# Two-slot pair buffer, four-slot scan state, and extra ordering waits for reused buffers on the Vector and Scalar engines

A Trainium2 kernel in raw Bass, reviewed for correctness before it was run.

## The reference

~~~python
import numpy as np
import jax
import jax.numpy as jnp
def _softmax(x, axis=-1):
    return jax.nn.softmax(x, axis=axis)
def _gelu(x):
    return jax.nn.gelu(x, approximate=True)
def _silu(x):
    return jax.nn.silu(x)
def _sigmoid(x):
    return jax.nn.sigmoid(x)
def _layernorm(x, axis=-1, eps=1e-05):
    m = jnp.mean(x, axis=axis, keepdims=True)
    v = jnp.var(x, axis=axis, keepdims=True)
    return (x - m) / jnp.sqrt(v + eps)
def _scatter_add(tgt, idx, src, axis=0):
    return tgt.at[idx].add(src)
def _segment_sum(src, seg, n):
    return jax.ops.segment_sum(src, seg, n)
kernel_name = 'mk_sandwich_d1_jaxref_r4_e4b3e1'
def setup_inputs(seed: int=0):
    np.random.seed(seed)
    _w = jnp.asarray
    def _L0_attn_setup():
        import jax, jax.numpy as jnp
        import numpy as np
        LN_EPS = 1e-05
        U_T = 1.0
        key = jax.random.key(seed)
        B, L, D, H = (2, 512, 256, 16)
        dk = D // H
        ks = jax.random.split(key, 4)
        x = jax.random.normal(ks[0], (B, L, D), jnp.float32)
        W_qkv = jax.random.normal(ks[1], (3 * D, D), jnp.float32) / np.sqrt(D)
        W_o = jax.random.normal(ks[2], (D, D), jnp.float32) / np.sqrt(D)
        W_LTM = jax.random.normal(ks[3], (H, dk, dk), jnp.float32) * 0.5
        return {'x': x, 'W_qkv': W_qkv, 'W_o': W_o, 'W_LTM': W_LTM, 'V_gs': jnp.zeros((H,), jnp.float32), 'V_T0': jnp.zeros((H,), jnp.float32), 'beta_tau': jnp.ones((H,), jnp.float32), 'beta_gm': jnp.ones((H,), jnp.float32) * 0.1, 'C_ch': jnp.ones((H,), jnp.float32), 'gamma': jnp.ones((H,), jnp.float32) * 0.1, 'alpha_ppd': jnp.ones((1,), jnp.float32), 'IC_threshold': jnp.ones((1,), jnp.float32)}
    _L0_attn_in = _L0_attn_setup()
    def _L0_ffn_setup():
        import jax, jax.numpy as jnp
        import numpy as np
        import math
        BETA = 0.9
        THRESHOLD = 1.0
        NUM_STEPS = 5
        ALPHA = 2.0
        @jax.custom_vjp
        def spike_fn(u):
            return (u > 0).astype(u.dtype)
        def _spike_fwd(u):
            return (spike_fn(u), u)
        def _spike_bwd(u, g):
            s = jnp.pi / 2.0 * ALPHA * u
            return (g * (ALPHA / 2.0) / (1.0 + s * s),)
        spike_fn.defvjp(_spike_fwd, _spike_bwd)
        key = jax.random.key(seed)
        k1, k2, k3 = jax.random.split(key, 3)
        n_embd = 256
        x = jax.random.normal(k1, (4, 512, n_embd), dtype=jnp.float32)
        W_fc = jax.random.normal(k2, (4 * n_embd, n_embd), dtype=jnp.float32) / math.sqrt(n_embd)
        W_proj = jax.random.normal(k3, (n_embd, 4 * n_embd), dtype=jnp.float32) / math.sqrt(4 * n_embd)
        return {'x': x, 'W_fc': W_fc, 'W_proj': W_proj}
    _L0_ffn_in = _L0_ffn_setup()
    _d = {'L0_attn_x': _L0_attn_in['x'], 'L0_attn_W_qkv': _L0_attn_in['W_qkv'], 'L0_attn_W_o': _L0_attn_in['W_o'], 'L0_attn_W_LTM': _L0_attn_in['W_LTM'], 'L0_attn_V_gs': _L0_attn_in['V_gs'], 'L0_attn_V_T0': _L0_attn_in['V_T0'], 'L0_attn_beta_tau': _L0_attn_in['beta_tau'], 'L0_attn_beta_gm': _L0_attn_in['beta_gm'], 'L0_attn_C_ch': _L0_attn_in['C_ch'], 'L0_attn_gamma': _L0_attn_in['gamma'], 'L0_attn_alpha_ppd': _L0_attn_in['alpha_ppd'], 'L0_attn_IC_threshold': _L0_attn_in['IC_threshold'], 'L0_ffn_W_fc': _L0_ffn_in['W_fc'], 'L0_ffn_W_proj': _L0_ffn_in['W_proj']}
    _x0 = _d['L0_attn_x']
    _d['L0_attn_x'] = jax.random.normal(jax.random.fold_in(jax.random.key(seed), 1), (8, 512, 256), dtype=_x0.dtype)
    del _x0
    return _d
def reference(L0_attn_x, L0_attn_W_qkv, L0_attn_W_o, L0_attn_W_LTM, L0_attn_V_gs, L0_attn_V_T0, L0_attn_beta_tau, L0_attn_beta_gm, L0_attn_C_ch, L0_attn_gamma, L0_attn_alpha_ppd, L0_attn_IC_threshold, L0_ffn_W_fc, L0_ffn_W_proj):
    def _L0_attn_ref(x, W_qkv, W_o, W_LTM, V_gs, V_T0, beta_tau, beta_gm, C_ch, gamma, alpha_ppd, IC_threshold):
        import jax, jax.numpy as jnp
        import numpy as np
        LN_EPS = 1e-05
        U_T = 1.0
        B, L, D = x.shape
        H, dk, _ = W_LTM.shape
        qkv = (x @ W_qkv.T).reshape(B, L, 3, H, dk)
        q, k, v = (qkv[:, :, 0], qkv[:, :, 1], qkv[:, :, 2])
        mu = k.mean(-1, keepdims=True)
        var = ((k - mu) ** 2).mean(-1, keepdims=True)
        k = (k - mu) / jnp.sqrt(var + LN_EPS)
        V_norm = (V_gs[:, None, None] - V_T0[:, None, None] + W_LTM) / U_T
        sp = jax.nn.softplus(V_norm)
        g_ch = beta_tau[:, None, None] * sp
        retention = jnp.exp(-g_ch / C_ch[:, None, None])
        G = beta_gm[:, None, None] * sp * jax.nn.sigmoid(V_norm)
        sign_mask = jnp.tanh(alpha_ppd * (g_ch - IC_threshold))
        coef = gamma[:, None, None] * sign_mask * G
        qL = jnp.moveaxis(q, 1, 0)
        kL = jnp.moveaxis(k, 1, 0)
        vL = jnp.moveaxis(v, 1, 0)
        def step(F, qkv_t):
            q_t, k_t, v_t = qkv_t
            hebbian = jnp.einsum('bhd,bhe->bhde', v_t, k_t)
            F = retention * F + coef * hebbian
            y_t = jnp.einsum('bhde,bhe->bhd', W_LTM + F, q_t)
            return (F, y_t)
        F0 = jnp.zeros((B, H, dk, dk), x.dtype)
        _, yL = jax.lax.scan(step, F0, (qL, kL, vL))
        y = jnp.moveaxis(yL, 0, 1).reshape(B, L, D)
        return y @ W_o.T
    def _L0_ffn_ref(x, W_fc, W_proj):
        import jax, jax.numpy as jnp
        import numpy as np
        import math
        BETA = 0.9
        THRESHOLD = 1.0
        NUM_STEPS = 5
        ALPHA = 2.0
        @jax.custom_vjp
        def spike_fn(u):
            return (u > 0).astype(u.dtype)
        def _spike_fwd(u):
            return (spike_fn(u), u)
        def _spike_bwd(u, g):
            s = jnp.pi / 2.0 * ALPHA * u
            return (g * (ALPHA / 2.0) / (1.0 + s * s),)
        spike_fn.defvjp(_spike_fwd, _spike_bwd)
        h = jnp.square(jax.nn.relu(jnp.einsum('bsd,fd->bsf', x, W_fc)))
        y = jnp.einsum('bsf,df->bsd', h, W_proj)
        def step(mem, _):
            reset = jax.lax.stop_gradient(spike_fn(mem - THRESHOLD))
            mem_new = BETA * mem + y - reset * THRESHOLD
            spk = spike_fn(mem_new - THRESHOLD)
            return (mem_new, spk)
        mem0 = jnp.zeros_like(y)
        _, spks = jax.lax.scan(step, mem0, None, length=NUM_STEPS)
        return jnp.sum(spks, axis=0) / NUM_STEPS
    x = L0_attn_x
    x = x + _layernorm(_L0_attn_ref(_layernorm(x, axis=-1), L0_attn_W_qkv, L0_attn_W_o, L0_attn_W_LTM, L0_attn_V_gs, L0_attn_V_T0, L0_attn_beta_tau, L0_attn_beta_gm, L0_attn_C_ch, L0_attn_gamma, L0_attn_alpha_ppd, L0_attn_IC_threshold), axis=-1)
    x = x + _layernorm(_L0_ffn_ref(_layernorm(x, axis=-1), L0_ffn_W_fc, L0_ffn_W_proj), axis=-1)
    return x
_drawn_inputs = setup_inputs
def setup_inputs(seed=0):
    import zlib
    import numpy as np
    out = dict(_drawn_inputs(seed))
    spreads = {'L0_attn_V_gs': (0.0, 2.0),
     'L0_attn_V_T0': (0.0, 2.0),
     'L0_attn_beta_tau': (1.0, 0.6),
     'L0_attn_beta_gm': (0.10000000149011612, 0.6),
     'L0_attn_C_ch': (1.0, 0.6),
     'L0_attn_gamma': (0.10000000149011612, 0.6)}
    factors = {}
    for name, (base, spread) in spreads.items():
        noise = np.random.default_rng([zlib.crc32(name.encode()), seed]).standard_normal(out[name].shape)
        drawn = base * np.exp(spread * noise) if base else spread * noise
        out[name] = jnp.asarray(drawn.astype(out[name].dtype))
    for name, factor in factors.items():
        out[name] = (out[name] * factor).astype(out[name].dtype)
    return out
~~~

## The kernel before

This version failed with a data race:

~~~text
RaceCondition: Single-core race (core 0)
WRITE(pair) without proper synchronization with prior op READ(pair) which is DVE instruction #87, but this WRITE is only synchronized with DVE instructions through #86.
Prior Instruction I-2098 : DVE TensorScalarPtr wait:S[pair_done]>=1 out=[dt.float32@state_set+1:[[1542, 128], [1, 256]]] in=[dt.float32@ret2_set:[[32, 128], [0, 256]], 0, dt.float32@pair_set:[[512, 128], [1, 256]]] op0=AluOpType.mult reverse0=False op1=AluOpType.add reverse1=False apply_transpose=False is_tensor_scalar_addr=False is_scalar_tensor_tensor=True is_tensor_tensor_scan=True negate_second_output=False 
Current Instruction I-2102 : DVE TensorScalarPtr wait:S[hebb_done]>=2 out=[dt.float32@pair_set:[[512, 128], [1, 256]]] in=[dt.float32@hebb_set+1024:[[2048, 128], [1, 256]], dt.float32@ret_set+8:[[32, 128], [1, 1]], dt.float32@hebb_set+1280:[[2048, 128], [1, 256]]] op0=AluOpType.mult reverse0=False op1=AluOpType.add reverse1=False apply_transpose=False is_tensor_scalar_addr=False is_scalar_tensor_tensor=True is_tensor_tensor_scan=False negate_second_output=False  update:S[pair_done]++1
~~~

~~~python
from contextlib import ExitStack
import numpy as np
import concourse.bass as bass
from concourse import mybir
F32 = mybir.dt.float32
ALU = mybir.AluOpType
ACT = mybir.ActivationFunctionType
AX = mybir.AxisListType
B, L, D, H, DK, F = 8, 512, 256, 16, 16, 1024
P = 128
KT = D // P
HALVES = KT
HH = H // HALVES
C = L // 2
TILES = L // P
FT = F // P
GRP = 4
SLOTS = 16
HS = SLOTS // HALVES
NS = 3
NZ = 8
LN_EPS = 1e-5
STEPS, BETA, THRESHOLD = 5, 0.9, 1.0
def spike_count(y):
    mem, spikes = np.float32(0), 0
    for _ in range(STEPS):
        reset = np.float32(mem - np.float32(THRESHOLD) > 0)
        mem = np.float32(np.float32(BETA) * mem + y) - reset * np.float32(THRESHOLD)
        spikes += int(mem - np.float32(THRESHOLD) > 0)
    return spikes
def spike_drives():
    out = []
    for k in range(1, STEPS + 1):
        low, high = np.float32(0), np.float32(2)
        while np.nextafter(low, high, dtype=np.float32) < high:
            mid = np.float32((low + high) / 2)
            low, high = (mid, high) if spike_count(mid) < k else (low, mid)
        out.append(float(low))
    return out
DRIVES = spike_drives()
def step_features(s):
    j = s % HS
    first = j // 2 + 8 * (j % 2)
    return s // HS, (first, first + 4)
def build(nc, x, w_qkv, w_o, w_fc, w_proj, w_ltm, head_params, shared_params, ident, head_mask, pick, out):
    ctx = ExitStack()
    with ctx:
        def sb(name, shape, dt=F32):
            return ctx.enter_context(nc.sbuf_tensor(name, shape, dt))
        def ps(name, shape):
            return ctx.enter_context(nc.psum_tensor(name, shape, F32))
        def sem(name):
            return ctx.enter_context(nc.semaphore(name))
        wqkv_sb = sb("wqkv_sb", [P, KT, 3 * D])
        wo_sb = sb("wo_sb", [P, HALVES, D])
        wfc_sb = sb("wfc_sb", [P, KT, F])
        wproj_sb = sb("wproj_sb", [P, FT, D])
        pick_sb = sb("pick_sb", [P, DK, P])
        ident_sb = sb("ident_sb", [P, P])
        mask_sb = sb("mask_sb", [P, HH])
        mean_sb = sb("mean_sb", [P, HH])
        wt = sb("wt", [P, HALVES * DK])
        hp = sb("hp", [P, 6, HALVES])
        shp = sb("shp", [P, 2])
        vn = sb("vn", [P, HALVES * DK])
        absv, zt, goc, marg, signm, sp_v, t0, t1, t2 = (
            sb(name, [P, HALVES * DK]) for name in "absv zt goc marg signm sp_v t0 t1 t2".split())
        gvt = sb("gvt", [P, HALVES])
        rch = sb("rch", [P, HALVES])
        ret = sb("ret", [P, HALVES * DK])
        ret2 = sb("ret2", [P, HALVES * DK])
        coef = sb("coef", [P, HALVES * DK])
        coefr = sb("coefr", [P, HALVES * DK])
        wblk = sb("wblk", [P, HALVES, DK, HH])
        cblk = sb("cblk", [P, HALVES, DK, HH])
        summer = sb("summer", [P, 2, HALVES, 4, GRP, 4 * HH])
        eps_sb = sb("eps_sb", [P, 2])
        ksum = sb("ksum", [P, KT, H])
        stats = [sb(f"stats{i}", [P, TILES, 6]) for i in range(4)]
        moments = [sb(f"moments{i}", [P, 3, TILES]) for i in range(4)]
        dev = [sb(f"dev{i}", [P, TILES]) for i in range(4)]
        rdev = [sb(f"rdev{i}", [P, TILES]) for i in range(4)]
        nmr = [sb(f"nmr{i}", [P, TILES]) for i in range(4)]
        xa = sb("xa", [P, TILES, D])
        xr = sb("xr", [P, TILES, D])
        xn = sb("xn", [P, TILES, D])
        xt = sb("xt", [P, KT, L])
        kc = sb("kc", [P, L])
        ksq = sb("ksq", [P, L])
        kdev = sb("kdev", [P, TILES * HH])
        krd = sb("krd", [P, TILES * HH])
        krx = sb("krx", [P, TILES * HH, DK])
        kf = sb("kf", [P, HALVES, L])
        qf = sb("qf", [P, HALVES, L])
        vf = sb("vf", [P, HALVES, L])
        qk = sb("qk", [P, HALVES, C])
        dv = sb("dv", [P, HALVES, C])
        hebb = sb("hebb", [P, 2, 2, L])
        pair = sb("pair", [P, 2, C])
        state = sb("state", [P, NS, 2, C + 1])
        prod = sb("prod", [P, NZ, 2, L])
        yt = sb("yt", [P, HALVES, L])
        oo = sb("oo", [P, TILES, D])
        on = sb("on", [P, TILES, D])
        x1 = sb("x1", [P, TILES, D])
        x1k = sb("x1k", [P, TILES, D])
        x1n = sb("x1n", [P, TILES, D])
        x1t = sb("x1t", [P, KT, L])
        hr = sb("hr", [P, 2, L])
        ht = sb("ht", [P, FT, L])
        yf = sb("yf", [P, TILES, D])
        spk = sb("spk", [P, TILES, D])
        sn = sb("sn", [P, TILES, D])
        res = sb("res", [P, TILES, D])
        p_rep = [ps(f"p_rep{i}", [P, 2, L]) for i in range(2)]
        p_y = [ps(f"p_y{i}", [P, L]) for i in range(HALVES)]
        p_a = ps("p_a", [P, L])
        p_c = ps("p_c", [P, L])
        S = {name: sem(name) for name in """
            x_in params_in tables_in weights_in again_in out_done keep_done
            setup_ready setup_exp centred tables_done setup_step
            n1_stats n1_diff n1_var n1_dev n1_step n1_done  xt_turned xt_done
            k_proj k_sq k_var k_dev k_rdev k_spread k_scale k_done  v_proj v_done  q_proj q_done
            qk_done own_sum dv_done
            rep_done hebb_done pair_done state_done prod_done sum_done y_copied y_done
            o_proj o_done n2_stats n2_diff n2_var n2_dev n2_step n2_done x1_done
            n3_stats n3_diff n3_var n3_dev n3_step n3_done  x1_turned x1t_done
            up_done relu_done h_done down_done yf_done
            spike_step n4_stats n4_diff n4_var n4_dev n4_step n4_done res_done""".split()}
        def wait(eng, name, value):
            if not isinstance(value, int) or value > 0:
                eng.wait_ge(S[name], value)
        def run(eng, iteration):
            iteration(0, True, False, False, True)
            iteration(1, True, True, False, True)
            with eng.Fori(2, B - 1) as g:
                iteration(g, True, True, True, True)
            iteration(B - 1, True, True, True, False)
            iteration(B, False, True, True, False)
            iteration(B + 1, False, False, True, False)
        def cols(u):
            at = (u % 2) * C + (u // 2) * P
            return slice(at, at + P)
        def x_tiles(a, b):
            return a[bass.ds(b * L, L), :].rearrange("(c p i) d -> p c i d", c=2, i=2)
        def tiles(t):
            return t[:, :, :].rearrange("p (c i) d -> p c i d", c=2)
        block = ctx.enter_context(nc.Block())
        @block.sync
        def _(sp):
            sp.dma_start(tiles(xa), x_tiles(x, 0)).then_inc(S["x_in"], 16)
            sp.dma_start(ident_sb[:, :], ident).then_inc(S["tables_in"], 16)
            sp.dma_start(wqkv_sb[:, :, :], w_qkv.rearrange("(t p) n -> p t n", p=P)).then_inc(S["tables_in"], 16)
            sp.dma_start(mask_sb[:, :], head_mask).then_inc(S["tables_in"], 16)
            sp.dma_start(wt[:, :], w_ltm).then_inc(S["params_in"], 16)
            sp.dma_start(hp[:, :, :], head_params).then_inc(S["params_in"], 16)
            sp.dma_start(shp[:, :], shared_params).then_inc(S["params_in"], 16)
            sp.dma_start(pick_sb[:, :, :], pick).then_inc(S["weights_in"], 16)
            sp.dma_start(wo_sb[:, :, :], w_o.rearrange("(t p) n -> p t n", p=P)).then_inc(S["weights_in"], 16)
            sp.dma_start(wfc_sb[:, :, :], w_fc.rearrange("(t p) n -> p t n", p=P)).then_inc(S["weights_in"], 16)
            sp.dma_start(wproj_sb[:, :, :], w_proj.rearrange("(t p) n -> p t n", p=P)).then_inc(S["weights_in"], 16)
            def iteration(g, now, before, two_before, after):
                if after:
                    wait(sp, "n1_done", TILES * (g + 1))
                    sp.dma_start(tiles(xa), x_tiles(x, g + 1)).then_inc(S["x_in"], 16)
                if before:
                    wait(sp, "x1_done", g - 1)
                    sp.dma_start(tiles(xr), x_tiles(x, g - 1)).then_inc(S["again_in"], 16)
                if two_before:
                    wait(sp, "res_done", g - 1)
                    sp.dma_start(x_tiles(out, g - 2), tiles(res)).then_inc(S["out_done"], 16)
                if before:
                    wait(sp, "x1_done", g)
                    sp.dma_start(x1k[:, :, :], x1[:, :, :]).then_inc(S["keep_done"], 16)
            run(sp, iteration)
            wait(sp, "out_done", 16 * B)
        @block.tensor
        def _(pe):
            def turn_x(b, t):
                wait(pe, "dv_done", 2 * b - 1)
                wait(pe, "xt_done", KT * b + t)
                wait(pe, "n1_done", TILES * (b + 1))
                for u in range(TILES):
                    last = pe.matmul(p_a[:, cols(u)], xn[:, u, t * P:(t + 1) * P], ident_sb[:, :],
                                     start=True, stop=True)
                last.then_inc(S["xt_turned"], 1)
            def project(b, first_col, done):
                for t in range(KT):
                    last = pe.matmul(p_a[:, :], wqkv_sb[:, t, first_col:first_col + P], xt[:, t, :],
                                     start=(t == 0), stop=(t == KT - 1))
                last.then_inc(S[done], 1)
            def project_k(b, half):
                wait(pe, "xt_done", KT * (b + 1))
                wait(pe, "k_done", 2 * b + half)
                project(b, D + half * P, "k_proj")
            def project_v(b, half):
                wait(pe, "k_dev", 2 * b + half + 1)
                wait(pe, "dv_done", 2 * b)
                project(b, 2 * D + half * P, "v_proj")
            def project_q(b, half):
                wait(pe, "v_done", 2 * b + half + 1)
                project(b, half * P, "q_proj")
            def key_variance(b, half):
                wait(pe, "k_sq", 2 * b + half + 1)
                for u in range(TILES):
                    last = pe.matmul(p_a[:, u * HH:(u + 1) * HH], ksq[:, u * P:(u + 1) * P], mean_sb[:, :],
                                     start=True, stop=True)
                last.then_inc(S["k_var"], 1)
            def key_scale(b, half):
                wait(pe, "k_spread", 2 * b + half + 1)
                wait(pe, "q_done", 2 * b + half + 1)
                for u in range(TILES):
                    scale = krx[:, u * HH:(u + 1) * HH, :].rearrange("p h e -> p (h e)")
                    last = pe.matmul(p_a[:, u * P:(u + 1) * P], scale, ident_sb[:, :], start=True, stop=True)
                last.then_inc(S["k_scale"], 1)
            def own_update(b, half, after):
                wait(pe, "qk_done", 2 * b + half + 1)
                if half == 0:
                    wait(pe, "k_done", 2 * b + 2)
                else:
                    wait(pe, "dv_done", 2 * b + 1)
                    if after:
                        wait(pe, "k_dev", 2 * b + 3)
                pe.matmul(p_a[:, 0:C], cblk[:, half, :, :].rearrange("p d h -> p (d h)"), qk[:, half, :],
                          start=True, stop=True).then_inc(S["own_sum"], 1)
            def replicate(b, s):
                half, features = step_features(s)
                wait(pe, "hebb_done", SLOTS * b + s - 1)
                if s % HS == 0:
                    wait(pe, "v_done", 2 * b + half + 1)
                for i, d in enumerate(features):
                    last = pe.matmul(p_rep[s % 2][:, i, :], pick_sb[:, d, :], vf[:, half, :], start=True, stop=True)
                last.then_inc(S["rep_done"], 1)
            def sums(b, m):
                half, dl = m // 4, m % 4
                if dl == 0:
                    wait(pe, "y_copied", 2 * (b - 1) + half + 1)
                    wait(pe, "q_done", 2 * b + half + 1)
                    pe.matmul(p_y[half][:, :], wblk[:, half, :, :].rearrange("p d h -> p (d h)"), qf[:, half, :],
                              start=True, stop=False, skip_group_check=True)
                wait(pe, "prod_done", SLOTS * b + 2 * m + 2)
                for i in range(2):
                    for grp in range(GRP):
                        s = 2 * m + grp // 2
                        last = pe.matmul(p_y[half][32 * grp:32 * grp + 32, i * C:(i + 1) * C],
                                         summer[:, i, half, dl, grp, :], prod[:, s % NZ, grp % 2, i * C:(i + 1) * C],
                                         start=False, stop=(dl == 3), skip_group_check=True)
                last.then_inc(S["sum_done"], 1)
            def project_out(b, t):
                wait(pe, "relu_done", FT * b)
                wait(pe, "o_done", 2 * b + t)
                wait(pe, "y_done", 2 * (b + 1))
                for i in range(2):
                    for half in range(HALVES):
                        last = pe.matmul(p_c[:, i * D:(i + 1) * D], yt[:, half, cols(2 * t + i)], wo_sb[:, half, :],
                                         start=(half == 0), stop=(half == HALVES - 1))
                last.then_inc(S["o_proj"], 1)
            def turn_x1(b, t):
                wait(pe, "o_done", 2 * (b + 1))
                wait(pe, "yf_done", TILES * b)
                wait(pe, "x1t_done", KT * b + t)
                wait(pe, "n3_done", TILES * (b + 1))
                for u in range(TILES):
                    last = pe.matmul(p_c[:, u * P:(u + 1) * P], x1n[:, u, t * P:(t + 1) * P], ident_sb[:, :],
                                     start=True, stop=True)
                last.then_inc(S["x1_turned"], 1)
            def up(b, f):
                wait(pe, "x1t_done", KT * (b + 1))
                wait(pe, "relu_done", FT * b + f)
                for t in range(KT):
                    last = pe.matmul(p_c[:, :], wfc_sb[:, t, f * P:(f + 1) * P], x1t[:, t, :],
                                     start=(t == 0), stop=(t == KT - 1))
                last.then_inc(S["up_done"], 1)
            def down(b, u, next_too):
                wait(pe, "h_done", FT * (b + 1))
                if next_too:
                    wait(pe, "o_done", 2 * (b + 2))
                wait(pe, "yf_done", TILES * b + u)
                for f in range(FT):
                    last = pe.matmul(p_c[:, 0:D], ht[:, f, u * P:(u + 1) * P], wproj_sb[:, f, :],
                                     start=(f == 0), stop=(f == FT - 1))
                last.then_inc(S["down_done"], 1)
            wait(pe, "tables_in", 48)
            turn_x(0, 0)
            turn_x(0, 1)
            wait(pe, "centred", 2)
            project_k(0, 0)
            key_variance(0, 0)
            project_v(0, 0)
            project_q(0, 0)
            key_scale(0, 0)
            wait(pe, "weights_in", 64)
            replicate(0, 0)
            wait(pe, "tables_done", 1)
            def iteration(g, now, before, two_before, after):
                for s in range(SLOTS):
                    if now and s < SLOTS - 1:
                        replicate(g, s + 1)
                    if now:
                        if s == 0: project_k(g, 1)
                        if s == 1: key_variance(g, 1)
                        if s == 2: project_v(g, 1)
                        if s == 3: project_q(g, 1)
                        if s == 4: key_scale(g, 1)
                        if s == 5: own_update(g, 0, after)
                    if two_before and s < 5:
                        up(g - 2, 3 + s)
                    if before and s == 6:
                        project_out(g - 1, 0)
                        project_out(g - 1, 1)
                    if after:
                        if s == 7: turn_x(g + 1, 0)
                        if s == 7: turn_x(g + 1, 1)
                        if s == 8: project_k(g + 1, 0)
                        if s == 9: key_variance(g + 1, 0)
                    if now and s == 9:
                        own_update(g, 1, after)
                    if after:
                        if s == 10: project_v(g + 1, 0)
                        if s == 11: project_q(g + 1, 0)
                        if s == 13: key_scale(g + 1, 0)
                    if two_before and 7 <= s < 7 + TILES:
                        down(g - 2, s - 7, before)
                    if before and s == 12:
                        turn_x1(g - 1, 0)
                        turn_x1(g - 1, 1)
                    if before and s >= 13:
                        up(g - 1, s - 13)
                    if before and s in (1, 3):
                        sums(g - 1, 6 + s // 2)
                    if now and s >= 5 and s % 2:
                        sums(g, (s - 5) // 2)
                    if after and s == SLOTS - 1:
                        replicate(g + 1, 0)
            run(pe, iteration)
        @block.scalar
        def _(act):
            wait(act, "setup_ready", 1)
            nc.scalar.activation(zt[:, :], absv[:, :], ACT.Exp, scale=-1.0).then_inc(S["setup_exp"], 1)
            wait(act, "setup_ready", 2)
            nc.scalar.activation(ret[:, :], goc[:, :], ACT.Exp, scale=-1.0)
            nc.scalar.activation(signm[:, :], marg[:, :], ACT.Tanh).then_inc(S["setup_exp"], 1)
            def deviation(n, b):
                wait(act, f"n{n}_var", b + 1)
                eps = eps_sb[:, 1:2] if n == 4 else eps_sb[:, 0:1]
                nc.scalar.activation(dev[n - 1][:, :], moments[n - 1][:, 2, :], ACT.Sqrt, bias=eps,
                                     scale=1.0 / D).then_inc(S[f"n{n}_dev"], 1)
            def norm(n, b, src, dst, used, count):
                wait(act, f"n{n}_step", 2 * (b + 1))
                wait(act, used, count)
                for u in range(TILES):
                    nc.scalar.activation(dst[:, u, :], src[:, u, :], ACT.Identity, scale=rdev[n - 1][:, u:u + 1],
                                         bias=nmr[n - 1][:, u:u + 1]).then_inc(S[f"n{n}_done"], 1)
            def copy(src, dst, ready, count, done):
                wait(act, ready, count)
                nc.scalar.copy(dst, src).then_inc(S[done], 1)
            def norm1(b):
                norm(1, b, xa, xn, "xt_turned", KT * b)
            def copy_xt(b):
                for t in range(KT):
                    copy(p_a[:, :], xt[:, t, :], "xt_turned", KT * b + t + 1, "xt_done")
            def square_k(b, half):
                wait(act, "k_proj", 2 * b + half + 1)
                wait(act, "k_done", 2 * b + half)
                nc.scalar.copy(kc[:, :], p_a[:, :])
                nc.scalar.activation(ksq[:, :], p_a[:, :], ACT.Square).then_inc(S["k_sq"], 1)
            def key_deviation(b, half):
                wait(act, "k_var", 2 * b + half + 1)
                nc.scalar.activation(kdev[:, :], p_a[:, 0:TILES * HH], ACT.Sqrt, bias=eps_sb[:, 0:1]).then_inc(
                    S["k_dev"], 1)
            def copy_v(b, half):
                copy(p_a[:, :], vf[:, half, :], "v_proj", 2 * b + half + 1, "v_done")
            def copy_q(b, half):
                wait(act, "prod_done", SLOTS * (b - 1) + HS * (half + 1))
                copy(p_a[:, :], qf[:, half, :], "q_proj", 2 * b + half + 1, "q_done")
            def copy_y(b, half):
                wait(act, "o_proj", 2 * b)
                copy(p_y[half][:, :], yt[:, half, :], "sum_done", HS * b + 4 * (half + 1), "y_copied")
            def copy_o(b, t):
                copy(p_c[:, :], oo[:, 2 * t:2 * t + 2, :].rearrange("p u d -> p (u d)"), "o_proj", 2 * b + t + 1,
                     "o_done")
            def copy_x1t(b):
                for t in range(KT):
                    copy(p_c[:, :], x1t[:, t, :], "x1_turned", KT * b + t + 1, "x1t_done")
            def hidden(b, f):
                wait(act, "up_done", FT * b + f + 1)
                nc.scalar.activation(hr[:, f % 2, :], p_c[:, :], ACT.Relu).then_inc(S["relu_done"], 1)
                wait(act, "relu_done", FT * b + f + 1)
                nc.scalar.activation(ht[:, f, :], hr[:, f % 2, :], ACT.Square).then_inc(S["h_done"], 1)
            def copy_yf(b, u):
                wait(act, "spike_step", STEPS * b)
                copy(p_c[:, 0:D], yf[:, u, :], "down_done", TILES * b + u + 1, "yf_done")
            deviation(1, 0)
            norm1(0)
            copy_xt(0)
            square_k(0, 0)
            key_deviation(0, 0)
            copy_v(0, 0)
            copy_q(0, 0)
            def iteration(g, now, before, two_before, after):
                b, b1, b2 = g + 1, g - 1, g - 2
                for s in range(SLOTS):
                    if now:
                        if s == 0: square_k(g, 1)
                        if s == 1: key_deviation(g, 1)
                        if s == 2: copy_v(g, 1)
                        if s == 3: copy_q(g, 1)
                    if before and s == 4: copy_y(b1, 1)
                    if two_before and s < 5: hidden(b2, 3 + s)
                    if after and s == 4: deviation(1, b)
                    if after and s == 5: norm1(b)
                    if before and s == 6:
                        copy_o(b1, 0)
                        copy_o(b1, 1)
                    if after and s == 7: copy_xt(b)
                    if before and s == 8:
                        deviation(2, b1)
                        norm(2, b1, oo, on, "x1_done", b1)
                    if after and s == 8: square_k(b, 0)
                    if after and s == 9: key_deviation(b, 0)
                    if two_before and 7 <= s < 7 + TILES: copy_yf(b2, s - 7)
                    if after and s == 10: copy_v(b, 0)
                    if before and s == 11:
                        deviation(3, b1)
                        norm(3, b1, x1, x1n, "x1_turned", KT * b1)
                    if after and s == 11: copy_q(b, 0)
                    if now and s == 12: copy_y(g, 0)
                    if before and s == 12: copy_x1t(b1)
                    if two_before and s == 13:
                        deviation(4, b2)
                        norm(4, b2, spk, sn, "res_done", b2)
                    if before and s >= 13: hidden(b1, s - 13)
            run(act, iteration)
        @block.vector
        def _(dve):
            v = nc.vector
            steps = [0]
            def step(ins):
                steps[0] += 1
                ins.then_inc(S["setup_step"], 1)
                dve.wait_ge(S["setup_step"], steps[0])
            def statistics(n, b, src, ready, count):
                wait(dve, ready, count)
                for u in range(TILES):
                    last = v.bn_stats(stats[n - 1][:, u, :], src[:, u, :])
                last.then_inc(S[f"n{n}_stats"], 1)
                wait(dve, f"n{n}_stats", b + 1)
                st, mo = stats[n - 1], moments[n - 1]
                v.tensor_tensor(mo[:, 0, :], st[:, :, 1], st[:, :, 4], ALU.add)
                v.tensor_tensor(mo[:, 1, :], st[:, :, 1], st[:, :, 4], ALU.subtract).then_inc(S[f"n{n}_diff"], 1)
                v.tensor_tensor(mo[:, 2, :], st[:, :, 2], st[:, :, 5], ALU.add).then_inc(S[f"n{n}_diff"], 1)
                wait(dve, f"n{n}_diff", 3 * b + 1)
                v.scalar_tensor_tensor(mo[:, 1, :], mo[:, 1, :], D / 4, mo[:, 1, :], ALU.mult, ALU.mult).then_inc(
                    S[f"n{n}_diff"], 1)
                wait(dve, f"n{n}_diff", 3 * (b + 1))
                v.tensor_tensor(mo[:, 2, :], mo[:, 2, :], mo[:, 1, :], ALU.add).then_inc(S[f"n{n}_var"], 1)
            def scales(n, b):
                wait(dve, f"n{n}_dev", b + 1)
                wait(dve, f"n{n}_done", TILES * b)
                v.reciprocal(rdev[n - 1][:, :], dev[n - 1][:, :]).then_inc(S[f"n{n}_step"], 1)
                wait(dve, f"n{n}_step", 2 * b + 1)
                v.scalar_tensor_tensor(nmr[n - 1][:, :], moments[n - 1][:, 0, :], -0.5, rdev[n - 1][:, :], ALU.mult,
                                       ALU.mult).then_inc(S[f"n{n}_step"], 1)
            def key_reciprocal(b, half):
                wait(dve, "k_dev", 2 * b + half + 1)
                v.reciprocal(krd[:, :], kdev[:, :]).then_inc(S["k_rdev"], 1)
                wait(dve, "k_rdev", 2 * b + half + 1)
                v.tensor_copy(krx[:, :, :], krd[:, :].unsqueeze(2).broadcast_to([P, TILES * HH, DK])).then_inc(
                    S["k_spread"], 1)
            def norm_k(b, half):
                wait(dve, "k_scale", 2 * b + half + 1)
                wait(dve, "qk_done", 2 * (b - 1) + half + 1)
                v.tensor_tensor(kf[:, half, :], p_a[:, :], kc[:, :], ALU.mult).then_inc(S["k_done"], 1)
            def own_value(b, half):
                wait(dve, "own_sum", 2 * b + half + 1)
                v.tensor_tensor(dv[:, half, :], p_a[:, 0:C], vf[:, half, 0:C], ALU.mult).then_inc(S["dv_done"], 1)
            def add_own(b, half):
                wait(dve, "y_copied", 2 * b + half + 1)
                wait(dve, "dv_done", 2 * b + half + 1)
                v.tensor_tensor(yt[:, half, 0:C], yt[:, half, 0:C], dv[:, half, :], ALU.add).then_inc(S["y_done"], 1)
            def hebbian(b, s):
                wait(dve, "rep_done", SLOTS * b + s + 1)
                if s % HS == 0:
                    wait(dve, "k_done", 2 * b + s // HS + 1)
                key = kf[:, s // HS, :].unsqueeze(1).broadcast_to([P, 2, L])
                v.tensor_tensor(hebb[:, s % 2, :, :], p_rep[s % 2][:, :, :], key, ALU.mult).then_inc(
                    S["hebb_done"], 1)
            def pairs(b, s):
                half, features = step_features(s)
                wait(dve, "hebb_done", SLOTS * b + s + 1)
                for i, d in enumerate(features):
                    r = half * DK + d
                    v.scalar_tensor_tensor(pair[:, i, :], hebb[:, s % 2, i, 0:C], ret[:, r:r + 1],
                                           hebb[:, s % 2, i, C:L], ALU.mult, ALU.add).then_inc(S["pair_done"], 1)
            def states(b, s):
                half, features = step_features(s)
                wait(dve, "prod_done", SLOTS * b + s + 1 - NS)
                for i, d in enumerate(features):
                    r = half * DK + d
                    wait(dve, "pair_done", 2 * (SLOTS * b + s) + i + 1)
                    last = v.tensor_tensor_scan(state[:, s % NS, i, 1:C + 1], ret2[:, r:r + 1].broadcast_to([P, C]),
                                                pair[:, i, :], 0.0, ALU.mult, ALU.add)
                last.then_inc(S["state_done"], 1)
            def spikes(b, j):
                if j == 0:
                    wait(dve, "yf_done", TILES * (b + 1))
                    wait(dve, "n4_done", TILES * b)
                    v.tensor_scalar(spk[:, :, :], yf[:, :, :], DRIVES[0], None, ALU.is_gt).then_inc(
                        S["spike_step"], 1)
                else:
                    wait(dve, "spike_step", STEPS * b + j)
                    v.scalar_tensor_tensor(spk[:, :, :], yf[:, :, :], DRIVES[j], spk[:, :, :], ALU.is_gt,
                                           ALU.add).then_inc(S["spike_step"], 1)
            v.memset(eps_sb[:, 0:1], LN_EPS)
            v.memset(eps_sb[:, 1:2], LN_EPS * STEPS ** 2)
            for r in range(NS):
                v.memset(state[:, r, :, 0:1], 0.0)
            step(v.memset(summer[:, :, :, :, :, :], 0.0))
            statistics(1, 0, xa, "x_in", 16)
            wait(dve, "params_in", 48)
            step(v.tensor_tensor(gvt[:, :], hp[:, 0, :], hp[:, 1, :], ALU.subtract))
            for half in range(HALVES):
                hs = slice(half * DK, (half + 1) * DK)
                last = v.tensor_scalar(vn[:, hs], wt[:, hs], gvt[:, half:half + 1], None, ALU.add)
            step(last)
            step(v.tensor_scalar(absv[:, :], vn[:, :], -1.0, None, ALU.mult))
            v.tensor_tensor(absv[:, :], absv[:, :], vn[:, :], ALU.max).then_inc(S["setup_ready"], 1)
            wait(dve, "setup_exp", 1)
            step(v.tensor_scalar(t0[:, :], zt[:, :], 2.0, None, ALU.add))
            step(v.reciprocal(t0[:, :], t0[:, :]))
            step(v.tensor_tensor(t0[:, :], t0[:, :], zt[:, :], ALU.mult))
            step(v.tensor_tensor(t1[:, :], t0[:, :], t0[:, :], ALU.mult))
            step(v.tensor_scalar(t2[:, :], t1[:, :], 1.0 / 15, None, ALU.mult))
            for n in (13, 11, 9, 7, 5, 3):
                step(v.scalar_tensor_tensor(t2[:, :], t2[:, :], 1.0 / n, t1[:, :], ALU.add, ALU.mult))
            step(v.scalar_tensor_tensor(t2[:, :], t2[:, :], 1.0, t0[:, :], ALU.add, ALU.mult))
            step(v.tensor_scalar(t2[:, :], t2[:, :], 2.0, None, ALU.mult))
            step(v.scalar_tensor_tensor(sp_v[:, :], vn[:, :], 0.0, t2[:, :], ALU.max, ALU.add))
            step(v.reciprocal(rch[:, :], hp[:, 4, :]))
            for half in range(HALVES):
                hs = slice(half * DK, (half + 1) * DK)
                step(v.tensor_scalar(t0[:, hs], sp_v[:, hs], hp[:, 2, half:half + 1], None, ALU.mult))
                v.tensor_scalar(goc[:, hs], t0[:, hs], rch[:, half:half + 1], None, ALU.mult)
                last = v.tensor_scalar(marg[:, hs], t0[:, hs], shp[:, 1:2], shp[:, 0:1], ALU.subtract, ALU.mult)
            last.then_inc(S["setup_ready"], 1)
            scales(1, 0)
            wait(dve, "tables_in", 48)
            kw = wqkv_sb[:, :, D:2 * D].rearrange("p t (h e) -> p t h e", e=DK)
            v.tensor_scalar(mean_sb[:, :], mask_sb[:, :], 1.0 / DK, None, ALU.mult)
            for t in range(KT):
                last = v.tensor_reduce(ksum[:, t, :], kw[:, t, :, :], AX.X, ALU.add)
            step(last)
            step(v.tensor_scalar(ksum[:, :, :], ksum[:, :, :], 1.0 / DK, None, ALU.mult))
            for t in range(KT):
                v.tensor_tensor(kw[:, t, :, :], kw[:, t, :, :], ksum[:, t, :].unsqueeze(2).broadcast_to([P, H, DK]),
                                ALU.subtract).then_inc(S["centred"], 1)
            step(v.tensor_scalar(t1[:, :], zt[:, :], 1.0, None, ALU.add))
            step(v.reciprocal(t1[:, :], t1[:, :]))
            step(v.scalar_tensor_tensor(t2[:, :], vn[:, :], 0.0, zt[:, :], ALU.is_ge, ALU.max))
            step(v.tensor_tensor(t1[:, :], t1[:, :], t2[:, :], ALU.mult))
            for half in range(HALVES):
                hs = slice(half * DK, (half + 1) * DK)
                step(v.scalar_tensor_tensor(t0[:, hs], sp_v[:, hs], hp[:, 3, half:half + 1], t1[:, hs], ALU.mult,
                                            ALU.mult))
            wait(dve, "setup_exp", 2)
            for half in range(HALVES):
                hs = slice(half * DK, (half + 1) * DK)
                step(v.scalar_tensor_tensor(coef[:, hs], signm[:, hs], hp[:, 5, half:half + 1], t0[:, hs], ALU.mult,
                                            ALU.mult))
            v.tensor_tensor(ret2[:, :], ret[:, :], ret[:, :], ALU.mult)
            step(v.tensor_tensor(coefr[:, :], coef[:, :], ret[:, :], ALU.mult))
            key_reciprocal(0, 0)
            norm_k(0, 0)
            mask = mask_sb[:, :].unsqueeze(1)
            for half in range(HALVES):
                hs = slice(half * DK, (half + 1) * DK)
                for weight, to in ((wt, wblk), (coef, cblk)):
                    v.tensor_tensor(to[:, half, :, :], mask.broadcast_to([P, DK, HH]),
                                    weight[:, hs].unsqueeze(2).broadcast_to([P, DK, HH]), ALU.mult)
                for i, weight in enumerate((coefr, coef)):
                    for dl in range(4):
                        by_group = weight[:, hs].rearrange("p (g l) -> p g l", g=GRP)[:, :, dl]
                        last = v.tensor_tensor(summer[:, i, half, dl, :, dl * HH:(dl + 1) * HH],
                                               mask.broadcast_to([P, GRP, HH]),
                                               by_group.unsqueeze(2).broadcast_to([P, GRP, HH]), ALU.mult)
            last.then_inc(S["tables_done"], 1)
            wait(dve, "tables_done", 1)
            def iteration(g, now, before, two_before, after):
                b, b1, b2 = g + 1, g - 1, g - 2
                for s in range(SLOTS):
                    ends = (g, s - 1) if s > 0 else (g - 1, SLOTS - 1)
                    ending = now if s > 0 else before
                    if ending: pairs(*ends)
                    if now: hebbian(g, s)
                    if ending: states(*ends)
                    if now and s == 2: key_reciprocal(g, 1)
                    if after and s == 4: statistics(1, b, xa, "x_in", 16 * (b + 1))
                    if before and s == 4: add_own(b1, 1)
                    if now and s == 5: norm_k(g, 1)
                    if after and s == 5: scales(1, b)
                    if now and s == 6: own_value(g, 0)
                    if before and s == 7: statistics(2, b1, oo, "o_done", 2 * (b1 + 1))
                    if before and s == 8: scales(2, b1)
                    if after and s == 10: key_reciprocal(b, 0)
                    if now and s == 10: own_value(g, 1)
                    if before and s == 10: statistics(3, b1, x1, "x1_done", b1 + 1)
                    if before and s == 11: scales(3, b1)
                    if two_before and s in (10, 11, 12):
                        for j in {10: (0,), 11: (1, 2), 12: (3, 4)}[s]:
                            spikes(b2, j)
                    if now and s == 12: add_own(g, 0)
                    if two_before and s == 12: statistics(4, b2, spk, "spike_step", STEPS * (b2 + 1))
                    if two_before and s == 13: scales(4, b2)
                    if after and s == 13: norm_k(b, 0)
            run(dve, iteration)
        @block.gpsimd
        def _(pool):
            p = nc.gpsimd
            def read(b, s):
                wait(pool, "state_done", SLOTS * b + s + 1)
                wait(pool, "sum_done", HS * b + s // 2 - 3)
                if s % HS == 0:
                    wait(pool, "q_done", 2 * b + s // HS + 1)
                for i in range(2):
                    last = p.tensor_tensor(prod[:, s % NZ, :, i * C:(i + 1) * C], state[:, s % NS, :, i:i + C],
                                           qf[:, s // HS, i * C:(i + 1) * C].unsqueeze(1).broadcast_to([P, 2, C]),
                                           ALU.mult)
                last.then_inc(S["prod_done"], 1)
            def query_key(b, half):
                wait(pool, "k_done", 2 * b + half + 1)
                wait(pool, "q_done", 2 * b + half + 1)
                wait(pool, "dv_done", 2 * (b - 1) + half + 1)
                p.tensor_tensor(qk[:, half, :], qf[:, half, 0:C], kf[:, half, 0:C], ALU.mult).then_inc(
                    S["qk_done"], 1)
            def add_attention(b):
                wait(pool, "n2_done", TILES * (b + 1))
                wait(pool, "again_in", 16 * (b + 1))
                wait(pool, "n3_done", TILES * b)
                wait(pool, "keep_done", 16 * b)
                p.tensor_tensor(x1[:, :, :], on[:, :, :], xr[:, :, :], ALU.add).then_inc(S["x1_done"], 1)
            def add_feed_forward(b):
                wait(pool, "n4_done", TILES * (b + 1))
                wait(pool, "keep_done", 16 * (b + 1))
                wait(pool, "out_done", 16 * b)
                p.tensor_tensor(res[:, :, :], sn[:, :, :], x1k[:, :, :], ALU.add).then_inc(S["res_done"], 1)
            def iteration(g, now, before, two_before, after):
                for s in range(SLOTS):
                    if s > 0 and now: read(g, s - 1)
                    if s == 0 and before: read(g - 1, SLOTS - 1)
                    if now and s == 2: query_key(g, 0)
                    if now and s == 7: query_key(g, 1)
                    if before and s == 9: add_attention(g - 1)
                    if two_before and s == 14: add_feed_forward(g - 2)
            run(pool, iteration)
def constants():
    ident = np.eye(P, dtype=np.float32)
    head_of = np.arange(P) // DK
    head_mask = (head_of[:, None] == np.arange(HH)[None, :]).astype(np.float32)
    pick = np.zeros((P, DK, P), np.float32)
    for d in range(DK):
        pick[d * HH + head_of, d, np.arange(P)] = 1.0
    return ident, head_mask, pick
def kernel(**inputs):
    import concourse.bacc as _bacc
    from concourse import mybir as _mybir
    from concourse.bass_utils import run_bass_kernel_spmd as _run
    a = {k: np.asarray(v) for k, v in inputs.items()}
    def by_value_feature(w):
        return w.reshape(HALVES, HH, DK, -1).transpose(0, 2, 1, 3).reshape(D, -1)
    w_qkv = a["L0_attn_W_qkv"]
    w_qkv = np.concatenate([w_qkv[:2 * D], by_value_feature(w_qkv[2 * D:])]).T
    w_o = by_value_feature(a["L0_attn_W_o"].T)
    w_ltm = a["L0_attn_W_LTM"].reshape(HALVES, HH, DK, DK).transpose(1, 3, 0, 2).reshape(P, HALVES * DK)
    names = ["V_gs", "V_T0", "beta_tau", "beta_gm", "C_ch", "gamma"]
    by_head = np.stack([a["L0_attn_" + n].reshape(HALVES, HH).T for n in names], 1)
    head_params = np.repeat(by_head, DK, 0)
    shared = np.broadcast_to(np.concatenate([a["L0_attn_alpha_ppd"], a["L0_attn_IC_threshold"]])[None], (P, 2))
    ident, head_mask, pick = constants()
    given = {
        "x": a["L0_attn_x"].reshape(B * L, D), "w_qkv": w_qkv, "w_o": w_o, "w_fc": a["L0_ffn_W_fc"].T,
        "w_proj": a["L0_ffn_W_proj"].T, "w_ltm": w_ltm, "head_params": head_params, "shared_params": shared,
        "ident": ident, "head_mask": head_mask, "pick": pick,
    }
    nc = _bacc.Bacc("TRN2", target_bir_lowering=False, num_devices=1)
    arrays, args = {}, []
    for name, value in given.items():
        value = np.ascontiguousarray(value)
        arrays[f"in_{name}"] = value
        args.append(nc.dram_tensor(f"in_{name}", value.shape, _mybir.dt.from_np(value.dtype),
                                   kind="ExternalInput").ap())
    out = nc.dram_tensor("out", (B * L, D), _mybir.dt.float32, kind="ExternalOutput").ap()
    build(nc, *args, out)
    r = _run(nc, [arrays], core_ids=[0])
    return r.results[0]["out"].reshape(B, L, D)
~~~

## The change

The change removes the reported write-after-read race on `pair` by giving it two slots indexed by `s % 2` and making each `pairs` call wait for the scans two slots back. It raises `NS` to 4 so that the scan-state ring divides the 16 slots of a batch. It also adds semaphore waits at places where an engine overwrites a buffer that it read earlier itself: `hebb`, `kf`, `dv`, `stats`, `moments`, `hr` and `oo`.

~~~diff
--- before.py
+++ after.py
@@ -16,9 +16,9 @@
 FT = F // P
 GRP = 4
 SLOTS = 16
 HS = SLOTS // HALVES
-NS = 3
+NS = 4
 NZ = 8
 LN_EPS = 1e-5
 STEPS, BETA, THRESHOLD = 5, 0.9, 1.0
 def spike_count(y):
@@ -95,9 +95,9 @@
         vf = sb("vf", [P, HALVES, L])
         qk = sb("qk", [P, HALVES, C])
         dv = sb("dv", [P, HALVES, C])
         hebb = sb("hebb", [P, 2, 2, L])
-        pair = sb("pair", [P, 2, C])
+        pair = sb("pair", [P, 2, 2, C])
         state = sb("state", [P, NS, 2, C + 1])
         prod = sb("prod", [P, NZ, 2, L])
         yt = sb("yt", [P, HALVES, L])
         oo = sb("oo", [P, TILES, D])
@@ -376,15 +376,17 @@
             def copy_y(b, half):
                 wait(act, "o_proj", 2 * b)
                 copy(p_y[half][:, :], yt[:, half, :], "sum_done", HS * b + 4 * (half + 1), "y_copied")
             def copy_o(b, t):
+                wait(act, "n2_done", TILES * b)
                 copy(p_c[:, :], oo[:, 2 * t:2 * t + 2, :].rearrange("p u d -> p (u d)"), "o_proj", 2 * b + t + 1,
                      "o_done")
             def copy_x1t(b):
                 for t in range(KT):
                     copy(p_c[:, :], x1t[:, t, :], "x1_turned", KT * b + t + 1, "x1t_done")
             def hidden(b, f):
                 wait(act, "up_done", FT * b + f + 1)
+                wait(act, "h_done", FT * b + f - 1)
                 nc.scalar.activation(hr[:, f % 2, :], p_c[:, :], ACT.Relu).then_inc(S["relu_done"], 1)
                 wait(act, "relu_done", FT * b + f + 1)
                 nc.scalar.activation(ht[:, f, :], hr[:, f % 2, :], ACT.Square).then_inc(S["h_done"], 1)
             def copy_yf(b, u):
@@ -440,12 +442,14 @@
                 ins.then_inc(S["setup_step"], 1)
                 dve.wait_ge(S["setup_step"], steps[0])
             def statistics(n, b, src, ready, count):
                 wait(dve, ready, count)
+                wait(dve, f"n{n}_var", b)
                 for u in range(TILES):
                     last = v.bn_stats(stats[n - 1][:, u, :], src[:, u, :])
                 last.then_inc(S[f"n{n}_stats"], 1)
                 wait(dve, f"n{n}_stats", b + 1)
+                wait(dve, f"n{n}_step", 2 * b)
                 st, mo = stats[n - 1], moments[n - 1]
                 v.tensor_tensor(mo[:, 0, :], st[:, :, 1], st[:, :, 4], ALU.add)
                 v.tensor_tensor(mo[:, 1, :], st[:, :, 1], st[:, :, 4], ALU.subtract).then_inc(S[f"n{n}_diff"], 1)
                 v.tensor_tensor(mo[:, 2, :], st[:, :, 2], st[:, :, 5], ALU.add).then_inc(S[f"n{n}_diff"], 1)
@@ -469,38 +473,42 @@
                     S["k_spread"], 1)
             def norm_k(b, half):
                 wait(dve, "k_scale", 2 * b + half + 1)
                 wait(dve, "qk_done", 2 * (b - 1) + half + 1)
+                wait(dve, "hebb_done", SLOTS * (b - 1) + HS * (half + 1))
                 v.tensor_tensor(kf[:, half, :], p_a[:, :], kc[:, :], ALU.mult).then_inc(S["k_done"], 1)
             def own_value(b, half):
                 wait(dve, "own_sum", 2 * b + half + 1)
+                wait(dve, "y_done", 2 * (b - 1) + half + 1)
                 v.tensor_tensor(dv[:, half, :], p_a[:, 0:C], vf[:, half, 0:C], ALU.mult).then_inc(S["dv_done"], 1)
             def add_own(b, half):
                 wait(dve, "y_copied", 2 * b + half + 1)
                 wait(dve, "dv_done", 2 * b + half + 1)
                 v.tensor_tensor(yt[:, half, 0:C], yt[:, half, 0:C], dv[:, half, :], ALU.add).then_inc(S["y_done"], 1)
             def hebbian(b, s):
                 wait(dve, "rep_done", SLOTS * b + s + 1)
+                wait(dve, "pair_done", 2 * (SLOTS * b + s - 1))
                 if s % HS == 0:
                     wait(dve, "k_done", 2 * b + s // HS + 1)
                 key = kf[:, s // HS, :].unsqueeze(1).broadcast_to([P, 2, L])
                 v.tensor_tensor(hebb[:, s % 2, :, :], p_rep[s % 2][:, :, :], key, ALU.mult).then_inc(
                     S["hebb_done"], 1)
             def pairs(b, s):
                 half, features = step_features(s)
                 wait(dve, "hebb_done", SLOTS * b + s + 1)
+                wait(dve, "state_done", SLOTS * b + s - 1)
                 for i, d in enumerate(features):
                     r = half * DK + d
-                    v.scalar_tensor_tensor(pair[:, i, :], hebb[:, s % 2, i, 0:C], ret[:, r:r + 1],
+                    v.scalar_tensor_tensor(pair[:, s % 2, i, :], hebb[:, s % 2, i, 0:C], ret[:, r:r + 1],
                                            hebb[:, s % 2, i, C:L], ALU.mult, ALU.add).then_inc(S["pair_done"], 1)
             def states(b, s):
                 half, features = step_features(s)
                 wait(dve, "prod_done", SLOTS * b + s + 1 - NS)
                 for i, d in enumerate(features):
                     r = half * DK + d
                     wait(dve, "pair_done", 2 * (SLOTS * b + s) + i + 1)
                     last = v.tensor_tensor_scan(state[:, s % NS, i, 1:C + 1], ret2[:, r:r + 1].broadcast_to([P, C]),
-                                                pair[:, i, :], 0.0, ALU.mult, ALU.add)
+                                                pair[:, s % 2, i, :], 0.0, ALU.mult, ALU.add)
                 last.then_inc(S["state_done"], 1)
             def spikes(b, j):
                 if j == 0:
                     wait(dve, "yf_done", TILES * (b + 1))
~~~

## The check

The check is the build for the chip, then a run in the instruction-level simulator with its race detector on. The run must end, and the outputs must be finite and agree with the reference within bounds. The ways it can end:

A. it passes
B. a data race: two accesses to the same memory (SBUF, PSUM or DRAM) that nothing orders, a PSUM bank conflict among them
C. a semaphore race: a wait that different increments can meet, or an increment or clear that is not ordered with a wait and can change what the wait sees
D. deadlock or hang: instructions wait on each other for ever, whether the build finds the cycle, the simulator stops, or the run times out
E. NaN or inf turns up in an output or on the way
F. wrong values: finite, but they differ from the reference by more than the check allows
G. a read of memory that was never written or still holds another tile's data, or an access out of bounds
H. the build refuses the kernel: no space, an operand or instruction that the hardware rules do not allow, or a check of the builder such as low-precision accumulation
I. the chip stops the program with an error

## The review, before the run

The earlier race report shows, on DVE, that the detector wants a semaphore even between two instructions of one engine. Each reuse is therefore checked on that footing.

**Scan chain on DVE.** In each slot the order is `pairs(s-1)`, `hebbian(s)`, `states(s-1)`.
- `pair[:, s % 2]` was last read by `states(s-2)`. After that call `state_done` is 16b+s-1, exactly the new wait.
- `hebb[:, s % 2]` was last read by `pairs(s-2)`. That leaves `pair_done` at 2(16b+s-1), exactly the new wait.
- `state[:, s % 4]` was last read by Pool `read(s-4)`. `SLOTS * b + s + 1 - NS` gives 16b+s-3, which matches.
- With `NS = 3`, slots 15 and 0 of the next batch shared entry 0 while the wait reached only slot 13. Now 4, 2 and 8 all divide 16, so the rings hold across batches.
- Column 0 of `state` is cleared by `for r in range(NS)`.

**Other new waits.** Each names an increment earlier in the same engine's program, so none can block.
- `norm_k(b,0)` runs at slot 13 of trip b-1 with `hebb_done` at 16(b-1)+14; it asks for 16(b-1)+8. `norm_k(b,1)` asks for 16b and has 16b+6.
- `own_value(b,1)` asks `y_done` >= 2b; `add_own(b-1,1)` ran at slot 4, before slot 10.
- `hidden` asks 8b+f-1, the Square two steps back, which frees `hr[f % 2]`.
- `copy_o` asks 4b on `n2_done`, given by `norm(2, b-1)` in the previous trip.
- `statistics` asks b on `n_var` and 2b on `n_step`, covering `stats` and `moments`.
- Values at or below 0 are skipped when static, and a value of 0 passes at once in the loop.

**PSUM.** `p_a` passes through projections, variance, scale, own update and turns. Each writer waits for the previous reader: `k_done`, `k_sq`, `k_dev`, `v_done`, `q_done`, `dv_done` or `xt_done`. `own_update(b,1)` adds `k_dev` >= 2b+3 when the next batch's variance sits between.
- `p_c`: `up` waits on `relu_done`, `down` on `o_done` and `yf_done`, and `turn_x1` on `yf_done` 4b. The last `down` has no `o_done`, but `h_done` covers it.
- `p_y`: restart waits on `y_copied`. `p_rep`: `hebb_done` 16b+s-1.
- PSUM uses 4+2+1+1 = 8 banks.

**Cross-engine SBUF.** These are ordered, directly or through a chain:
- `prod`: `sum_done` 8b+s//2-3 names the sum that read slot s-8.
- `qf`: `prod_done` plus `q_proj`.
- `vf`: `project_v` waits `dv_done` 2b.
- `krx`: `k_scale`. `yt`: `o_proj`.
- `ht`: `up_done` follows the older `down`.
- `x1`: `n3_done` and `keep_done`.
- `x1k`: its DMA follows the `res_done` wait in the same SP trip.

Each recurring DMA semaphore has at most one transfer in flight.

**Deadlock.** Slot by slot, every wait names an earlier slot or a same-slot event that precedes the waiter. The tight place is slot 10. `project_v(g+1,0)` needs `own_value(g,1)`, which DVE issues before `spikes`; `spikes` needs `copy_yf(3)`, which follows `down(3)`. There is no cycle. The drain trips B and B+1 also close.

**Space.** SBUF comes to about 204,300 bytes per partition, under the roughly 208 KiB that the Trainium skill's SBUF page calls usable. The older version already built at about 4 KiB less.

**Values.** Even tokens fill columns 0 to 255. `pair` is r·h_even + h_odd, scanned with r². Even outputs use `coefr` on the prior state plus `dv`; odd outputs use `coef`. Group d = 4·grp+dl lands on partition 8d+head, matching `by_value_feature`. The softplus series is accurate to fp32. Spike counts rise monotonically at the sampled drives, so `DRIVES` is a valid set of thresholds.

**Least trust.** Spike counting turns rounding differences near a threshold into whole steps, so a few of about a million elements may differ from the reference. The bound must tolerate that. Second is the code after the old stopping point, which the earlier report says nothing about.

Chances: A 0.77, B 0.09, C 0.02, D 0.03, E 0.01, F 0.05, G 0.01, H 0.01, I 0.01.

Forecast: A

## The result

The version passed the check.

## Why

**The earlier report fixes what counts as ordered.** Its current instruction writes `pair_set` at offset 0, reads `hebb_set+1024` and waits `hebb_done>=2`. That is slot 1 of batch 0, first feature. The prior instruction writes `state_set+1` under `pair_done>=1`, so it is slot 0's first scan.

DVE order there is `pairs(0)`, `hebbian(1)`, `states(0)`, `pairs(1)`. The wait reaches `hebbian(1)`, instruction #86, and the scan is #87, one too late. A wait thus covers all DVE instructions up to the one it names, and program order alone did not cover the scan behind it.

**`pair`.** With `pair[:, s % 2, i, :]`, `pairs(s)` overwrites what `states(s-2)` read. `wait(dve, "state_done", SLOTS * b + s - 1)` asks for exactly that scan. By the same counting, the older wait `hebb_done` 16b+s+1 reaches `hebbian(s)`, which stands after `states(s-2)`. The second slot alone should therefore close the race (not run).

The wait value belongs to the slot count. Keeping one slot with this wait would leave `pairs(1)` waiting for 0, the same race again. Asking for 16b+s+1 would hang, because `states(s)` follows `pairs(s)` in DVE order. Reading a different parity from the one written would scan another step's pair and, at slot 0 of the first batch, memory that was never written.

**`state`.** `wait(dve, "prod_done", SLOTS * b + s + 1 - NS)` names the read `NS` slots back, which is the entry's last user in every slot only if the ring divides 16. With `NS = 3`, slot 15 and the next batch's slot 0 share entry 0, while the wait reaches only read 13. No other wait found ahead of slot 0's scan reaches read 15, so by this count that was a second fault, which the earlier run stopped too soon to show (not run). With 4, slot 0 waits for read 12, the last user of its entry.

**Other new waits.** They name the right events, and each increment comes earlier on the waiter's own engine, so none can hang.
- `hebb`: `pair_done` 2(16b+s-1) frees the half that `pairs(s-2)` read. `pairs(s-1)` had already waited for `hebbian(s-1)`, which follows that read.
- `hr`: `h_done` 8b+f-1 frees the half that Square f-2 read. The step before had already waited for Relu f-1, which follows that Square.
- `kf`, `dv`, `stats`, `moments` and `oo`: their last users lie far enough back that other waits on the same engine also cover them, by counting.

**Rings on other engines.** `prod` slot s waits `sum_done` 8b+s//2-3, which names the sum that read s-8. For s=9 that is 1, the first sum. `p_rep` waits `hebb_done` 16b+s-1. `p_a` and `p_c` change hands on the waits of their readers.

**Numbers.** `pair` holds r·h_even + h_odd, and the scan multiplies by `ret2`. The pass confirms that the outputs meet the bounds.

**What is not settled.** No run leaves out a single wait, or uses `NS = 3` with the two-slot `pair`. Which additions were needed rests on counting. How close any spike count came to a threshold is not shown.

## On a chip

Speed is also open, since nothing shown times the kernel; no chip run is shown.

## The review in hindsight

The forecast was right. The deciding step was to read the report as a rule for DVE and ACT instructions with no explicit drain between them, "the detector wants a semaphore even between two instructions of one engine", and then to compare each wait value with the last reader of the reused slot. The `NS = 3` count across the batch boundary was the best single find, since the earlier run had stopped before that place.

One thing was left unused. The report also says how far a wait reaches: "only synchronized with DVE instructions through #86". Applied to the new code, with ACT counted like DVE, this gives that `hebb_done` already covers `states(s-2)` once `pair` has two slots, and that `hebb` and `hr` were covered by waits one step earlier. The review matched each new wait to its buffer but did not separate what repairs a fault from what merely restates an existing order. That did not affect the forecast.

The deadlock paragraph claims a slot-by-slot check and prints only slot 10, so a reader has to redo the rest.

## What to carry to other kernels

When a race report says a wait covers an engine "through" some instruction, list that engine's program order and see on which side the last reader falls; one extra buffer slot can move it to the covered side. This count is for a compute engine's own instructions; DMAs issued from one engine need not complete in order. Check the wait value and the slot count together, because a value right for two slots can be a race with one. For a ring indexed by a slot number that restarts each batch, check that the ring size divides the slots per batch, or work out the first slots of the next batch by hand.
